# A change to a kernel

A Trainium2 kernel in Tile for eight cores. Each change is traced through the code before it is run; then its result is given, and at the end why.

## The inputs

From the reference program:

~~~python
kernel_name = 'mk_seq_postln_d1_jaxref_r4_6c9aba'
~~~

The reference program's inputs, by name, type and shape, before any split over the cores:

~~~text
L0_attn_x: bfloat16 [1, 4096, 256]
L0_attn_Wq: bfloat16 [256, 256]
L0_attn_bq: bfloat16 [256]
L0_attn_Wk: bfloat16 [256, 64]
L0_attn_bk: bfloat16 [64]
L0_attn_Wv: bfloat16 [256, 64]
L0_attn_bv: bfloat16 [64]
L0_attn_Wo: bfloat16 [256, 256]
L0_attn_bo: bfloat16 [256]
L0_ffn_W_r: bfloat16 [256, 256]
L0_ffn_W_k: bfloat16 [256, 256]
L0_ffn_W_v: bfloat16 [256, 256]
L0_ffn_mu_r: bfloat16 [256]
L0_ffn_mu_k: bfloat16 [256]
~~~

## The kernel

This version passes the check below.

~~~python
from concourse import bass, mybir
from concourse.libnrt import PhysicalAddress, get_dma_mask_from_physical, logical_to_physical_core_id
from concourse.masks import make_identity
BF = mybir.dt.bfloat16
F32 = mybir.dt.float32
ACT = mybir.ActivationFunctionType
ALU = mybir.AluOpType
ENG = mybir.EngineType
NEG = -(2.0**100)
def input_shard_spec():
    return {}
def kernel(tc, ins, outs):
    nc = tc.nc
    x = ins["L0_attn_x"]
    out = outs[0]
    groups = [list(range(8))]
    with (
        tc.sbuf_pool(name="const", bufs=1) as cp,
        tc.sbuf_pool(name="work", bufs=2) as wp,
        tc.psum_pool(name="ps_s", bufs=2) as ps_s,
        tc.psum_pool(name="ps_a", bufs=2) as ps_a,
        tc.psum_pool(name="ps_t", bufs=1) as ps_t,
        tc.psum_pool(name="ps_o", bufs=1) as ps_o,
        tc.manual_schedule(engines={ENG.PE, ENG.Activation, ENG.DVE, ENG.Pool}),
    ):
        braw = cp.tile([1, 320], BF, name="braw")
        brow = cp.tile([128, 704], BF, name="brow")
        x_sb = cp.tile([128, 5, 256], BF, name="x_sb")
        wq = cp.tile([128, 2, 256], BF, name="wq")
        wk = cp.tile([128, 2, 64], BF, name="wk")
        wv = cp.tile([128, 2, 64], BF, name="wv")
        wo = cp.tile([128, 2, 256], BF, name="wo")
        wr = cp.tile([128, 2, 256], BF, name="wr")
        wkf = cp.tile([128, 2, 256], BF, name="wkf")
        wvf = cp.tile([128, 2, 256], BF, name="wvf")
        vm = cp.tile([16, 128], BF, name="vm")
        junk = cp.tile([128, 128], BF, name="junk")
        dummy = cp.tile([128, 1], F32, name="dummy")
        ident = cp.tile([128, 128], BF, name="ident")
        row0 = cp.tile([128, 128], BF, name="row0")
        nhalf = cp.tile([128, 1], F32, name="nhalf")
        gm = cp.tile([128, 4], F32, name="gm")
        mm = cp.tile([128, 64], BF, name="mm")
        mx = cp.tile([128, 64], BF, name="mx")
        lm = cp.tile([128, 2, 128], BF, name="lm")
        lx = cp.tile([128, 2, 128], BF, name="lx")
        tbl = cp.tile([128, 2, 8], F32, name="tbl")
        core = cp.tile([128, 2], F32, name="core")
        wk2 = cp.tile([128, 2, 4, 2, 16], BF, name="wk2")
        wq2 = cp.tile([128, 2, 2, 4, 32], BF, name="wq2")
        xT = cp.tile([128, 2, 640], BF, name="xT")
        kr = cp.tile([128, 640], BF, name="kr")
        k4 = cp.tile([128, 4, 640], BF, name="k4")
        qT = cp.tile([128, 2, 514], BF, name="qT")
        vv = cp.tile([128, 9, 4, 17], BF, name="vv")
        starts = [0, 128, 256, 384, 512, 64, 192, 320, 448]
        muc = cp.tile([128, 8], F32, name="muc")
        o_sb = cp.tile([128, 5, 256], BF, name="o_sb")
        rl = cp.tile([128, 5, 16], F32, name="rl")
        zT = cp.tile([128, 2, 514], BF, name="zT")
        z_sb = cp.tile([128, 5, 256], BF, name="z_sb")
        mine = cp.tile([128, 4, 256], BF, name="mine")
        every = cp.tile([128, 7, 4, 256], BF, name="every")
        outv = out[0].rearrange("(r t p) f -> t p r f", r=8, t=4)
        def kxn(ap):
            return ap.rearrange("(o p) n -> p o n", p=128)
        def xrows(start, n):
            return x[0, bass.ds(start, n), :].rearrange("(t p) c -> p t c", p=128)
        pid = nc.sync.partition_id()
        nc.scalar.dma_start(wk[:], kxn(ins["L0_attn_Wk"][:, :]))
        nc.scalar.dma_start(wq[:], kxn(ins["L0_attn_Wq"][:, :]))
        nc.sync.dma_start(x_sb[:, 1:3, :], xrows(pid * 512, 256))
        nc.sync.dma_start(x_sb[:, 0:1, :], xrows((pid * 512 + 3968) % 4096, 128))
        nc.sync.dma_start(x_sb[:, 3:5, :], xrows(pid * 512 + 256, 256))
        nc.sync.dma_start(wv[:], kxn(ins["L0_attn_Wv"][:, :]))
        nc.sync.dma_start(wkf[:], kxn(ins["L0_ffn_W_k"][:, :]))
        nc.sync.dma_start(wo[:], kxn(ins["L0_attn_Wo"][:, :]))
        nc.sync.dma_start(wr[:], kxn(ins["L0_ffn_W_r"][:, :]))
        nc.sync.dma_start(wvf[:], kxn(ins["L0_ffn_W_v"][:, :]))
        nc.gpsimd.dma_start(braw[:, 0:256], ins["L0_attn_bq"][:].unsqueeze(0))
        nc.gpsimd.dma_start(braw[:, 256:320], ins["L0_attn_bk"][:].unsqueeze(0))
        nc.vector.memset(junk[:], 0.0)
        nc.scalar.activation(dummy[:], junk[:, 0:1], ACT.Exp)
        nc.vector.memset(ident[:], 0.0)
        nc.vector.memset(mm[:], 0.0)
        nc.gpsimd.affine_select(out=ident[:], in_=ident[:], compare_op=ALU.not_equal, fill=1.0,
                                base=0, pattern=[[-1, 128]], channel_multiplier=1)
        for hf in range(2):
            rows = slice(64 * hf, 64 * hf + 64)
            nc.gpsimd.affine_select(out=mm[rows, :], in_=mm[rows, :], compare_op=ALU.is_ge, fill=NEG,
                                    base=0, pattern=[[1, 64]], channel_multiplier=-1)
        nc.vector.memset(brow[:], 0.0)
        nc.vector.memset(row0[:], 0.0)
        nc.vector.memset(row0[0:1, :], 1.0)
        nc.vector.memset(lm[:], 0.0)
        nc.vector.memset(tbl[:], 0.0)
        nc.vector.memset(tbl[:, 0, 0:1], 1.0)
        nc.vector.memset(tbl[:, 1, 1:8], 1.0)
        nc.vector.memset(nhalf[:], -0.5)
        nc.vector.memset(vv[:, :, :, 16:17], 1.0)
        nc.vector.memset(vm[:], 0.0)
        for e in range(2):
            nc.vector.tensor_copy(wk2[:, :, :, e, :], wk[:].rearrange("p o (g d) -> p o g d", g=4))
        for o in range(2):
            nc.vector.tensor_copy(wq2[:, o].rearrange("p j g r -> p g j r"),
                                  wq[:, o, :].rearrange("p (g j r) -> p g j r", g=4, j=2))
        nc.vector.tensor_copy(brow[0:1, 256:384].rearrange("a (g e d) -> a g e d", g=4, e=2),
                              braw[:, 256:320].rearrange("a (g d) -> a g d", g=4).unsqueeze(2).to_broadcast([1, 4, 2, 16]))
        nc.vector.tensor_copy(brow[0:1, 0:256].rearrange("a (j g r) -> a g j r", j=2, g=4),
                              braw[:, 0:256].rearrange("a (g j r) -> a g j r", g=4, j=2))
        ppid = nc.gpsimd.partition_id()
        nc.gpsimd.tensor_copy(core[:], tbl[:, :, bass.ds(ppid, 1)].rearrange("p a b -> p (a b)"))
        nc.gpsimd.dma_start(brow[0:1, 384:448], ins["L0_attn_bv"][:].unsqueeze(0))
        nc.gpsimd.dma_start(vm[0:2, :], ins["L0_ffn_mu_r"][:].rearrange("(o p) -> o p", p=128))
        nc.gpsimd.dma_start(vm[2:4, :], ins["L0_ffn_mu_k"][:].rearrange("(o p) -> o p", p=128))
        nc.gpsimd.dma_start(brow[0:1, 448:704], ins["L0_attn_bo"][:].unsqueeze(0))
        def masks():
            for hf in range(2):
                rows = slice(64 * hf, 64 * hf + 64)
                idr = ident[rows, 64 * hf : 64 * hf + 64]
                nc.vector.tensor_copy(lm[rows, :, 64:128], idr.unsqueeze(1).to_broadcast([64, 2, 64]))
                nc.vector.tensor_copy(lx[rows].rearrange("p a (b c) -> p (a b) c", b=2),
                                      idr.unsqueeze(1).to_broadcast([64, 4, 64]))
            nc.vector.tensor_reduce(gm[:], ident[:].rearrange("p (h i d) -> p i h d", h=2, i=4), axis=mybir.AxisListType.XY,
                                    op=ALU.add)
            nc.vector.tensor_scalar(mx[:], mm[:], -1.0, NEG, op0=ALU.mult, op1=ALU.add)
            for hf in range(2):
                nc.vector.memset(lm[64 * hf : 64 * hf + 1, :, 64:128], 0.0)
                nc.vector.memset(mm[64 * hf : 64 * hf + 1, :], NEG)
            for hf in range(2):
                row = slice(64 * hf, 64 * hf + 1)
                nc.gpsimd.tensor_copy(lm[row, 1, 0:64], core[row, 0:1].to_broadcast([1, 64]))
                nc.gpsimd.tensor_copy(lx[row, 1, :].rearrange("p (b c) -> p b c", b=2)[:, :, 1:64],
                                      core[row, 0:1].unsqueeze(1).to_broadcast([1, 2, 63]))
        filled = []
        po_now = [ps_o.tile([128, 512], F32, name="po", tag="o")]
        def fill(n):
            for i in range(n):
                nc.tensor.matmul(po_now[0][:, 272:512], lhsT=junk[:], rhs=junk[:, 0:1].to_broadcast([128, 240]),
                                 start=not filled, stop=False, skip_group_check=True)
                filled.append(1)
        def columns(dst, src, n):
            pc = ps_a.tile([128, 16], BF, name="pc", tag="a")
            nc.tensor.transpose(pc[:], src[:], ident[0:16, 0:16])
            nc.vector.tensor_copy(dst, pc[:, 0:n])
        def copy(eng, dst, src):
            if eng == "v":
                nc.vector.tensor_copy(dst, src)
            else:
                nc.scalar.copy(dst, src)
        xtp = ps_s.tile([128, 8, 2, 128], BF, name="xtp", tag="s")
        def xt(t):
            for o in range(2):
                nc.tensor.transpose(xtp[:, t, o, :], x_sb[:, t, 128 * o : 128 * o + 128], ident[:])
        def xt_copy(t0, t1, eng):
            for t in range(t0, t1):
                copy(eng, xT[:, :, 128 * t : 128 * t + 128], xtp[:, t])
        def kproj(t0, t1, eng):
            c0, c1 = 128 * t0, 128 * t1
            pk = ps_a.tile([128, 512], F32, name="pk", tag="a")
            for o in range(2):
                nc.tensor.matmul(pk[:, 0 : c1 - c0], lhsT=wk2[:, o].rearrange("p g e d -> p (g e d)"),
                                 rhs=xT[:, o, c0:c1], start=(o == 0), stop=False)
            nc.tensor.matmul(pk[:, 0 : c1 - c0], lhsT=brow[:, 256:384], rhs=row0[:, 0:1].to_broadcast([128, c1 - c0]), start=False, stop=True)
            copy(eng, kr[:, c0:c1], pk[:, 0 : c1 - c0])
        def kmask(t0, t1, which=range(4)):
            c0, c1 = 128 * t0, 128 * t1
            for i in which:
                nc.vector.tensor_scalar(k4[:, i, c0:c1], kr[:, c0:c1], gm[:, i : i + 1], None, op0=ALU.mult)
        def qproj(t0, t1, eng):
            c1 = 128 * t1
            q0 = max(128 * t0, 127)
            n = c1 - q0
            skip = 128 - q0 if q0 < 128 else 0
            two = n <= 256
            pq = None
            for jj in range(2):
                if pq is None or not two:
                    pq = ps_a.tile([128, 512], F32, name="pq", tag="a")
                b = 256 * jj if two else 0
                for o in range(2):
                    nc.tensor.matmul(pq[:, b : b + n], lhsT=wq2[:, o, jj].rearrange("p g r -> p (g r)"),
                                     rhs=xT[:, o, q0:c1], start=(o == 0), stop=False, skip_group_check=True)
                nc.tensor.matmul(pq[:, b : b + n], lhsT=brow[:, 128 * jj : 128 * jj + 128],
                                 rhs=row0[:, 0:1].to_broadcast([128, n]), start=False, stop=True, skip_group_check=True)
                if not two:
                    copy(eng, qT[:, jj, q0 + skip - 128 : c1 - 128], pq[:, skip:n])
            if two:
                pj = pq[:].rearrange("p (j c) -> p j c", j=2)
                copy(eng, qT[:, :, q0 + skip - 128 : c1 - 128], pj[:, :, skip:n])
                if skip:
                    copy("v", qT[:, :, 512:513], pj[:, :, 0:1])
        def vproj(w0, w1):
            pv = ps_a.tile([128, 5, 64], F32, name="pv", tag="a")
            for w in range(w0, w1):
                for o in range(2):
                    nc.tensor.matmul(pv[:, w - w0, :], lhsT=xT[:, o, starts[w] : starts[w] + 128], rhs=wv[:, o, :],
                                     start=(w == w0 and o == 0), stop=False, skip_group_check=True)
            n = w1 - w0
            nc.tensor.matmul(pv[:, 0:n, :], lhsT=row0[:, 0:128], rhs=brow[:, 384:448].unsqueeze(1).to_broadcast([128, n, 64]),
                             start=False, stop=True, skip_group_check=True)
            nc.vector.tensor_copy(vv[:, w0:w1, :, 0:16], pv[:, 0:n, :].rearrange("p w (g d) -> p w g d", g=4))
        def head(v, jj):
            return 4 * (v // 2) + 2 * jj + v % 2
        probs = {}
        def scores(p, kind, fill_n=0):
            s = ps_s.tile([128, 1024], F32, name="s", tag="s")
            if kind == 2:
                l, m = lx[:, 1 if p == 0 else 0, :], mx
            else:
                l, m = lm[:, 1 if p + kind == 0 else 0, :], mm
            for hf in range(2):
                rows = slice(64 * hf, 64 * hf + 64)
                nc.tensor.matmul(s[:, 512 * hf : 512 * hf + 512], lhsT=l[rows],
                                 rhs=m[rows, :].unsqueeze(1).to_broadcast([64, 8, 64]),
                                 start=True, stop=False, skip_group_check=True)
            fill(fill_n)
            for i in range(4):
                for hf in range(2):
                    rows = slice(64 * hf, 64 * hf + 64)
                    c = 512 * hf + 128 * i
                    for par in range(2) if kind == 2 else (kind,):
                        b = 2 * p + par
                        if kind == 2:
                            dst, k0, n = s[64 * par : 64 * par + 64, c : c + 128], 64 * b, 64
                        else:
                            dst, k0, n = s[:, c : c + 128], 64 + 64 * b, 128
                        nc.tensor.matmul(dst, lhsT=k4[rows, i, k0 : k0 + n], rhs=qT[rows, :, 64 * b : 64 * b + 64],
                                         start=False, stop=(i == 3), skip_group_check=True)
            pr = wp.tile([128, 1024], BF, name=f"p{kind}", tag=f"p{kind}")
            nc.scalar.activation(pr[:], s[:], ACT.Exp, scale=0.25)
            probs[p, kind] = pr
        def values_main(p):
            po_now[0] = ps_o.tile([128, 512], F32, name="po", tag="o")
            po = po_now[0][:, 0:272].rearrange("p (h d) -> p h d", h=16)
            probs[p, "o"] = po
            for v in range(8):
                for jj in range(2):
                    c = 128 * v + 64 * jj
                    for par in range(2):
                        win = (5 + p) if par == 0 else p + 1
                        nc.tensor.matmul(po[64 * par : 64 * par + 64, head(v, jj), :], lhsT=probs[p, par][:, c : c + 64],
                                         rhs=vv[:, win, v // 2, :], start=(v == 0 and jj == 0), stop=False,
                                         skip_group_check=True)
        def values_extra(p):
            po = probs[p, "o"]
            for v in range(8):
                for jj in range(2):
                    c = 128 * v + 64 * jj
                    for par in range(2):
                        q = slice(64 * par, 64 * par + 64)
                        nc.tensor.matmul(po[q, head(v, jj), :], lhsT=probs[p, 2][q, c : c + 64], rhs=vv[q, p, v // 2, :],
                                         start=False, stop=(v == 7 and jj == 1), skip_group_check=True)
            normalize(p + 1, po, 128)
        def normalize(t, po, n):
            nc.vector.reciprocal(rl[0:n, t, :], po[0:n, :, 16])
            nc.vector.tensor_tensor(
                o_sb[0:n, t, :].rearrange("p (h d) -> p h d", h=16), po[0:n, :, 0:16],
                rl[0:n, t, :].unsqueeze(2).to_broadcast([n, 16, 16]), op=ALU.mult)
        def scores_halo():
            s = ps_s.tile([128, 2, 512], F32, name="s", tag="s")
            for i in range(4):
                for hf in range(2):
                    rows = slice(64 * hf, 64 * hf + 64)
                    nc.tensor.matmul(s[:, hf, 2 * i : 2 * i + 2], lhsT=k4[rows, i, 0:128], rhs=qT[rows, :, 512:513],
                                     start=(i == 0), stop=(i == 3), skip_group_check=True)
            ph = wp.tile([128, 2, 8], BF, name="ph", tag="ph")
            nc.scalar.activation(ph[:], s[:, :, 0:8], ACT.Exp, scale=0.25)
            probs["halo"] = ph
        def values_halo():
            ph = probs["halo"]
            po_now[0] = ps_o.tile([128, 512], F32, name="po", tag="o")
            po = po_now[0][:, 0:272].rearrange("p (h d) -> p h d", h=16)
            for v in range(8):
                for jj in range(2):
                    c = 2 * (v % 4) + jj
                    nc.tensor.matmul(po[0:1, head(v, jj), :], lhsT=ph[:, v // 4, c : c + 1],
                                     rhs=vv[:, 0, v // 2, :], start=(v == 0 and jj == 0), stop=(v == 7 and jj == 1),
                                     skip_group_check=True)
            normalize(0, po, 1)
        def layernorm(dst, src, n, eng="v"):
            st = wp.tile([128, 6], F32, name="st", tag="st")
            mv = wp.tile([128, 2], F32, name="mv", tag="mv")
            ve = wp.tile([128, 2], F32, name="ve", tag="ve")
            nc.vector.bn_stats(st[0:n, :], src)
            nc.vector.bn_aggr(mv[0:n, :], st[0:n, :])
            nc.vector.tensor_scalar(ve[0:n, 1:2], mv[0:n, 1:2], 1e-5, None, op0=ALU.add)
            nc.gpsimd.tensor_tensor(ve[0:n, 0:1], ve[0:n, 1:2], nhalf[0:n, :], op=ALU.pow)
            if eng == "v":
                return lambda: nc.vector.tensor_scalar(dst, src, mv[0:n, 0:1], ve[0:n, 0:1], op0=ALU.subtract,
                                                       op1=ALU.mult)
            nc.vector.scalar_tensor_tensor(ve[0:n, 1:2], mv[0:n, 0:1], -1.0, ve[0:n, 0:1], op0=ALU.mult, op1=ALU.mult)
            return lambda: nc.scalar.activation(dst, src, ACT.Identity, scale=ve[0:n, 0:1], bias=ve[0:n, 1:2])
        pend = {}
        def rows_of(t):
            return 1 if t == 0 else 128
        def o_transpose(t):
            n = rows_of(t)
            pt = ps_t.tile([128, 2, 128], BF, name="pot", tag="t")
            for o in range(2):
                nc.tensor.transpose(pt[:, o, 0:n], o_sb[0:n, t, 128 * o : 128 * o + 128], ident[0:n, 0:n])
            oT = wp.tile([128, 2, 128], BF, name="oT", tag="oT")
            nc.scalar.copy(oT[:, :, 0:n], pt[:, :, 0:n])
            pend["oT", t] = oT
        def project_out(t):
            n, oT = rows_of(t), pend["oT", t]
            y = ps_a.tile([128, 256], F32, name="y", tag="a")
            xs = slice(127, 128) if t == 0 else slice(0, 128)
            nc.tensor.matmul(y[0:n, :], lhsT=ident[:, xs], rhs=x_sb[:, t, :], start=True, stop=False)
            nc.tensor.matmul(y[0:n, :], lhsT=row0[:, 0:n], rhs=brow[:, 448:704], start=False, stop=False)
            for o in range(2):
                nc.tensor.matmul(y[0:n, :], lhsT=oT[:, o, 0:n], rhs=wo[:, o, :], start=False, stop=(o == 1))
            pend["z", t] = layernorm(z_sb[0:n, t, :], y[0:n, :], n)
        def z_apply(t):
            pend["z", t]()
        def z_transpose(t):
            n = rows_of(t)
            pz = ps_t.tile([128, 2, 128], BF, name="pz", tag="t")
            for o in range(2):
                nc.tensor.transpose(pz[:, o, 0:n], z_sb[0:n, t, 128 * o : 128 * o + 128], ident[0:n, 0:n])
            if t == 0:
                nc.vector.tensor_scalar(zT[:, :, 0:1], pz[:, :, 0:1], core[:, 1:2], None, op0=ALU.mult)
            else:
                nc.vector.tensor_copy(zT[:, :, 128 * t - 127 : 128 * t + 1], pz[:])
        wT = {}
        def ffn_weight(name, eng):
            w = {"r": wr, "k": wkf, "v": wvf}[name]
            pw = ps_a.tile([128, 2, 256], BF, name="pw", tag="a")
            for co in range(2):
                for do in range(2):
                    nc.tensor.transpose(pw[:, co, 128 * do : 128 * do + 128],
                                        w[:, do, 128 * co : 128 * co + 128], ident[:])
            wt = cp.tile([128, 2, 256], BF, name=f"w{name}T")
            if name == "v":
                if eng == "v":
                    nc.vector.tensor_scalar(wt[:], pw[:], 0.5, None, op0=ALU.mult)
                else:
                    nc.scalar.activation(wt[:], pw[:], ACT.Copy, scale=0.5)
            else:
                copy(eng, wt[:], pw[:])
            wT[name] = wt
        def ffn_scale(name, s, eng):
            ws = cp.tile([128, 2, 256], BF, name=f"w{name}T{s}")
            for co in range(2):
                c = 4 * s + (0 if name == "r" else 2) + co
                eng.tensor_scalar(ws[:, co, :], wT[name][:, co, :], muc[:, c : c + 1], None, op0=ALU.mult)
            wT[name, s] = ws
        def zs(t, s, o):
            c = 128 * t - 127 - s
            return zT[:, o, c : c + 128]
        def ffn_k(t):
            pk = ps_t.tile([128, 2, 128], F32, name="pkf", tag="t")
            for m in range(2):
                for s in range(2):
                    for o in range(2):
                        nc.tensor.matmul(pk[:, m, :], lhsT=wT["k", s][:, o, 128 * m : 128 * m + 128], rhs=zs(t, s, o),
                                         start=(m == 0 and s == 0 and o == 0), stop=(m == 1 and s == 1 and o == 1),
                                         skip_group_check=True)
            kl = wp.tile([128, 2, 128], BF, name="kl", tag="kl")
            nc.scalar.activation(kl[:], pk[:], ACT.Relu)
            ka = wp.tile([128, 2, 128], BF, name="ka", tag="ka")
            nc.vector.tensor_tensor(ka[:], kl[:], kl[:], op=ALU.mult)
            pend["ka", t] = ka
        def ffn_r(t):
            pr = ps_a.tile([128, 256], F32, name="pr", tag="a")
            for s in range(2):
                for o in range(2):
                    nc.tensor.matmul(pr[:], lhsT=zs(t, s, o), rhs=wT["r", s][:, o, :],
                                     start=(s == 0 and o == 0), stop=(s == 1 and o == 1))
            th = wp.tile([128, 256], F32, name="th", tag="th")
            nc.scalar.activation(th[:], pr[:], ACT.Tanh, scale=0.5)
            pend["th", t] = th
        def ffn_v(t):
            ka = pend["ka", t]
            pv = ps_a.tile([128, 256], F32, name="pvf", tag="a")
            for m in range(2):
                nc.tensor.matmul(pv[:], lhsT=ka[:, m, :], rhs=wT["v"][:, m, :], start=(m == 0), stop=(m == 1))
            gt = wp.tile([128, 256], F32, name="gt", tag="gt")
            nc.vector.scalar_tensor_tensor(gt[:], pend["th", t][:], 1.0, pv[:], op0=ALU.add, op1=ALU.mult)
            u = wp.tile([128, 256], F32, name="u", tag="u")
            (nc.gpsimd if t < 4 else nc.vector).tensor_tensor(u[:], gt[:], z_sb[:, t, :], op=ALU.add)
            pend["out", t] = layernorm(mine[:, t - 1, :], u[:], 128)
        def out_apply(t):
            pend["out", t]()
        def send(cc, t):
            for arm in tc.SwitchCoreId([ENG.Pool, ENG.SP], n=256):
                rank = arm.logical % 8
                if rank:
                    dst = logical_to_physical_core_id(arm.logical - rank, arm.node_id_4, trn_type="TRN2")
                    pa = PhysicalAddress.from_phys(dst, node_id=arm.node_id_4)
                    cc.remote_dma(every[:, rank - 1, t, :], mine[:, t, :], remote_sem=cc.sems[t], pid=pa.pnc,
                                  routing_id=pa.rid, dma_engine_mask=get_dma_mask_from_physical(arm.pa.phys, dst))
                else:
                    if t == 0:
                        cc.wait_entry_barrier(synchronizes=[every[:]])
                    inc = 0
                    for r in range(1, 8):
                        src = logical_to_physical_core_id(arm.logical + r, arm.node_id_4, trn_type="TRN2")
                        inc += bin(get_dma_mask_from_physical(src, arm.pa.phys)).count("1")
                    cc.wait_inc(cc.sems[t], inc, acquire=[every[:, :, t, :]])
                    nc.sync.dma_start(outv[t][:, 0, :], mine[:, t, :])
                    nc.sync.dma_start(outv[t][:, 1:8, :], every[:, :, t, :])
        fill(14)
        xt(1)
        xt_copy(1, 2, "v")
        xt(0)
        xt_copy(0, 1, "s")
        masks()
        fill(3)
        xt(2)
        xt(3)
        xt(4)
        kproj(0, 2, "s")
        qproj(0, 2, "v")
        kmask(0, 2)
        xt_copy(2, 3, "s")
        xt_copy(3, 4, "s")
        xt_copy(4, 5, "s")
        scores(0, 0, 4)
        kproj(2, 5, "v")
        scores(0, 1)
        qproj(2, 5, "v")
        kmask(2, 5)
        vproj(0, 2)
        vproj(5, 6)
        scores(0, 2)
        values_main(0)
        scores(1, 0)
        vproj(2, 5)
        values_extra(0)
        vproj(6, 9)
        scores(1, 1)
        columns(muc[:, 0:4], vm, 4)
        ffn_weight("r", "s")
        nc.vector.tensor_scalar(muc[:, 4:8], muc[:, 0:4], -1.0, 1.0, op0=ALU.mult, op1=ALU.add)
        o_transpose(1)
        scores(1, 2)
        values_main(1)
        ffn_scale("r", 0, nc.gpsimd)
        ffn_scale("r", 1, nc.vector)
        project_out(1)
        scores(2, 0)
        values_extra(1)
        scores_halo()
        ffn_weight("k", "s")
        scores(2, 1)
        o_transpose(2)
        z_apply(1)
        values_halo()
        ffn_scale("k", 0, nc.vector)
        scores(2, 2)
        z_transpose(1)
        values_main(2)
        project_out(2)
        o_transpose(0)
        scores(3, 0)
        values_extra(2)
        project_out(0)
        ffn_scale("k", 1, nc.vector)
        scores(3, 1)
        z_apply(2)
        o_transpose(3)
        z_apply(0)
        ffn_weight("v", "v")
        scores(3, 2)
        z_transpose(0)
        z_transpose(2)
        values_main(3)
        project_out(3)
        ffn_k(1)
        values_extra(3)
        ffn_r(1)
        z_apply(3)
        o_transpose(4)
        ffn_v(1)
        ffn_k(2)
        z_transpose(3)
        project_out(4)
        ffn_r(2)
        z_apply(4)
        with tc.collective(replica_groups=groups, shared_outs=[every[:]], sems=4) as cc:
            ffn_v(2)
            out_apply(1)
            send(cc, 0)
            ffn_k(3)
            ffn_r(3)
            z_transpose(4)
            out_apply(2)
            send(cc, 1)
            ffn_v(3)
            ffn_k(4)
            ffn_r(4)
            out_apply(3)
            send(cc, 2)
            ffn_v(4)
            out_apply(4)
            send(cc, 3)
~~~

## The check

Each version is built for the chip and then run in the instruction-level simulator with its race detector on. The run must end, and the outputs must be finite and agree with the reference within bounds. A version can fail by a data race, a semaphore race, a deadlock, NaN or inf, wrong values, a read of memory that it has not written, or a refusal by the build. The simulator fills memory that was never written with NaN and refuses most reads of bytes that still belong to an earlier tile. Tile gives a tile its slot at its first write; tiles of one tag take their slots in the order in which the code first writes them, while other ready work may be reordered; a deadlock over slots is found when the kernel is built. The race detector takes semaphore waits and drains, with what follows from them, as order. Queue order serves between TensorE's matmuls and transposes, except in the row-tile case below; on another engine it does not order a compute instruction's write after an earlier compute instruction's read, whatever the distance. It also counts as data races, when nothing orders them, two engines on one PSUM bank and 32-partition quadrant, reads included; two matmuls from different row tiles of one tiling mode into one bank and quadrant; and two Pool instructions in which different Q7 cores both read or both write the same 16 partitions, the cores being counted from each operand's start partition. A wait on an engine's compute instruction covers its earlier compute instructions. Most reads of SBUF or PSUM bytes last written under another tensor's name are refused, padding included.

## Change 1, to the kernel above

~~~diff
--- before.py
+++ after.py
@@ -1,3 +1,4 @@
+import itertools
 from concourse import bass, mybir
 from concourse.libnrt import PhysicalAddress, get_dma_mask_from_physical, logical_to_physical_core_id
 from concourse.masks import make_identity
@@ -18,9 +19,8 @@
         tc.sbuf_pool(name="const", bufs=1) as cp,
         tc.sbuf_pool(name="work", bufs=2) as wp,
         tc.psum_pool(name="ps_s", bufs=2) as ps_s,
-        tc.psum_pool(name="ps_a", bufs=2) as ps_a,
-        tc.psum_pool(name="ps_t", bufs=1) as ps_t,
         tc.psum_pool(name="ps_o", bufs=1) as ps_o,
+        tc.psum_pool(name="ps_a", bufs=3) as ps_a,
         tc.manual_schedule(engines={ENG.PE, ENG.Activation, ENG.DVE, ENG.Pool}),
     ):
         braw = cp.tile([1, 320], BF, name="braw")
@@ -52,11 +52,11 @@
         kr = cp.tile([128, 640], BF, name="kr")
         k4 = cp.tile([128, 4, 640], BF, name="k4")
         qT = cp.tile([128, 2, 514], BF, name="qT")
-        vv = cp.tile([128, 9, 4, 17], BF, name="vv")
+        vv = cp.tile([128, 9, 4, 32], BF, name="vv")
         starts = [0, 128, 256, 384, 512, 64, 192, 320, 448]
         muc = cp.tile([128, 8], F32, name="muc")
+        rl = cp.tile([128, 5, 16], F32, name="rl")
         o_sb = cp.tile([128, 5, 256], BF, name="o_sb")
-        rl = cp.tile([128, 5, 16], F32, name="rl")
         zT = cp.tile([128, 2, 514], BF, name="zT")
         z_sb = cp.tile([128, 5, 256], BF, name="z_sb")
         mine = cp.tile([128, 4, 256], BF, name="mine")
@@ -74,7 +74,10 @@
         nc.sync.dma_start(x_sb[:, 3:5, :], xrows(pid * 512 + 256, 256))
         nc.sync.dma_start(wv[:], kxn(ins["L0_attn_Wv"][:, :]))
         nc.sync.dma_start(wkf[:], kxn(ins["L0_ffn_W_k"][:, :]))
-        nc.sync.dma_start(wo[:], kxn(ins["L0_attn_Wo"][:, :]))
+        for e in range(2):
+            for jj in range(2):
+                nc.sync.dma_start(wo[64 * jj : 64 * jj + 64, e, :],
+                                  ins["L0_attn_Wo"].rearrange("(g j e d) n -> j e g d n", g=4, j=2, e=2)[jj, e])
         nc.sync.dma_start(wr[:], kxn(ins["L0_ffn_W_r"][:, :]))
         nc.sync.dma_start(wvf[:], kxn(ins["L0_ffn_W_v"][:, :]))
         nc.gpsimd.dma_start(braw[:, 0:256], ins["L0_attn_bq"][:].unsqueeze(0))
@@ -97,7 +100,7 @@
         nc.vector.memset(tbl[:, 0, 0:1], 1.0)
         nc.vector.memset(tbl[:, 1, 1:8], 1.0)
         nc.vector.memset(nhalf[:], -0.5)
-        nc.vector.memset(vv[:, :, :, 16:17], 1.0)
+        nc.vector.memset(vv[:, :, :, 16:32], 1.0)
         nc.vector.memset(vm[:], 0.0)
         for e in range(2):
             nc.vector.tensor_copy(wk2[:, :, :, e, :], wk[:].rearrange("p o (g d) -> p o g d", g=4))
@@ -114,6 +117,8 @@
         nc.gpsimd.dma_start(vm[0:2, :], ins["L0_ffn_mu_r"][:].rearrange("(o p) -> o p", p=128))
         nc.gpsimd.dma_start(vm[2:4, :], ins["L0_ffn_mu_k"][:].rearrange("(o p) -> o p", p=128))
         nc.gpsimd.dma_start(brow[0:1, 448:704], ins["L0_attn_bo"][:].unsqueeze(0))
+        def part(shape, dtype=F32):
+            return ps_a.tile([128] + shape, dtype, name="part", tag="a")
         def masks():
             for hf in range(2):
                 rows = slice(64 * hf, 64 * hf + 64)
@@ -132,15 +137,13 @@
                 nc.gpsimd.tensor_copy(lm[row, 1, 0:64], core[row, 0:1].to_broadcast([1, 64]))
                 nc.gpsimd.tensor_copy(lx[row, 1, :].rearrange("p (b c) -> p b c", b=2)[:, :, 1:64],
                                       core[row, 0:1].unsqueeze(1).to_broadcast([1, 2, 63]))
-        filled = []
-        po_now = [ps_o.tile([128, 512], F32, name="po", tag="o")]
-        def fill(n):
+        xtp_f32 = ps_s.tile([128, 1024], F32, name="xtp", tag="s")
+        xtp = xtp_f32[:, 0:768].bitcast(BF).rearrange("p (t o c) -> p t o c", t=6, o=2)
+        def warm(n):
             for i in range(n):
-                nc.tensor.matmul(po_now[0][:, 272:512], lhsT=junk[:], rhs=junk[:, 0:1].to_broadcast([128, 240]),
-                                 start=not filled, stop=False, skip_group_check=True)
-                filled.append(1)
+                nc.tensor.matmul(xtp_f32[:, 768:1024], lhsT=junk[:], rhs=junk[:, 0:1].to_broadcast([128, 256]), start=True, stop=True)
         def columns(dst, src, n):
-            pc = ps_a.tile([128, 16], BF, name="pc", tag="a")
+            pc = part([16], BF)
             nc.tensor.transpose(pc[:], src[:], ident[0:16, 0:16])
             nc.vector.tensor_copy(dst, pc[:, 0:n])
         def copy(eng, dst, src):
@@ -148,7 +151,6 @@
                 nc.vector.tensor_copy(dst, src)
             else:
                 nc.scalar.copy(dst, src)
-        xtp = ps_s.tile([128, 8, 2, 128], BF, name="xtp", tag="s")
         def xt(t):
             for o in range(2):
                 nc.tensor.transpose(xtp[:, t, o, :], x_sb[:, t, 128 * o : 128 * o + 128], ident[:])
@@ -157,7 +159,7 @@
                 copy(eng, xT[:, :, 128 * t : 128 * t + 128], xtp[:, t])
         def kproj(t0, t1, eng):
             c0, c1 = 128 * t0, 128 * t1
-            pk = ps_a.tile([128, 512], F32, name="pk", tag="a")
+            pk = part([256], F32)
             for o in range(2):
                 nc.tensor.matmul(pk[:, 0 : c1 - c0], lhsT=wk2[:, o].rearrange("p g e d -> p (g e d)"),
                                  rhs=xT[:, o, c0:c1], start=(o == 0), stop=False)
@@ -167,31 +169,20 @@
             c0, c1 = 128 * t0, 128 * t1
             for i in which:
                 nc.vector.tensor_scalar(k4[:, i, c0:c1], kr[:, c0:c1], gm[:, i : i + 1], None, op0=ALU.mult)
-        def qproj(t0, t1, eng):
-            c1 = 128 * t1
-            q0 = max(128 * t0, 127)
-            n = c1 - q0
-            skip = 128 - q0 if q0 < 128 else 0
-            two = n <= 256
-            pq = None
+        def qproj(t, eng):
+            n = 1 if t == 0 else 128
+            q0 = 127 if t == 0 else 128 * t
+            d0 = 512 if t == 0 else q0 - 128
+            pq = part([2, 128], F32)
             for jj in range(2):
-                if pq is None or not two:
-                    pq = ps_a.tile([128, 512], F32, name="pq", tag="a")
-                b = 256 * jj if two else 0
                 for o in range(2):
-                    nc.tensor.matmul(pq[:, b : b + n], lhsT=wq2[:, o, jj].rearrange("p g r -> p (g r)"),
-                                     rhs=xT[:, o, q0:c1], start=(o == 0), stop=False, skip_group_check=True)
-                nc.tensor.matmul(pq[:, b : b + n], lhsT=brow[:, 128 * jj : 128 * jj + 128],
-                                 rhs=row0[:, 0:1].to_broadcast([128, n]), start=False, stop=True, skip_group_check=True)
-                if not two:
-                    copy(eng, qT[:, jj, q0 + skip - 128 : c1 - 128], pq[:, skip:n])
-            if two:
-                pj = pq[:].rearrange("p (j c) -> p j c", j=2)
-                copy(eng, qT[:, :, q0 + skip - 128 : c1 - 128], pj[:, :, skip:n])
-                if skip:
-                    copy("v", qT[:, :, 512:513], pj[:, :, 0:1])
+                    nc.tensor.matmul(pq[:, jj, 0:n], lhsT=wq2[:, o, jj].rearrange("p g r -> p (g r)"),
+                                     rhs=xT[:, o, q0 : q0 + n], start=(jj == 0 and o == 0), stop=False, skip_group_check=True)
+                nc.tensor.matmul(pq[:, jj, 0:n], lhsT=brow[:, 128 * jj : 128 * jj + 128],
+                                 rhs=row0[:, 0:1].to_broadcast([128, n]), start=False, stop=(jj == 1), skip_group_check=True)
+            copy(eng, qT[:, :, d0 : d0 + n], pq[:, :, 0:n])
         def vproj(w0, w1):
-            pv = ps_a.tile([128, 5, 64], F32, name="pv", tag="a")
+            pv = part([4, 64], F32)
             for w in range(w0, w1):
                 for o in range(2):
                     nc.tensor.matmul(pv[:, w - w0, :], lhsT=xT[:, o, starts[w] : starts[w] + 128], rhs=wv[:, o, :],
@@ -203,18 +194,19 @@
         def head(v, jj):
             return 4 * (v // 2) + 2 * jj + v % 2
         probs = {}
+        ids = itertools.count()
+        pend = {}
         def scores(p, kind, fill_n=0):
             s = ps_s.tile([128, 1024], F32, name="s", tag="s")
             if kind == 2:
                 l, m = lx[:, 1 if p == 0 else 0, :], mx
             else:
                 l, m = lm[:, 1 if p + kind == 0 else 0, :], mm
-            for hf in range(2):
+            for hf in list(range(2)) * (fill_n + 1):
                 rows = slice(64 * hf, 64 * hf + 64)
                 nc.tensor.matmul(s[:, 512 * hf : 512 * hf + 512], lhsT=l[rows],
                                  rhs=m[rows, :].unsqueeze(1).to_broadcast([64, 8, 64]),
                                  start=True, stop=False, skip_group_check=True)
-            fill(fill_n)
             for i in range(4):
                 for hf in range(2):
                     rows = slice(64 * hf, 64 * hf + 64)
@@ -230,33 +222,37 @@
             pr = wp.tile([128, 1024], BF, name=f"p{kind}", tag=f"p{kind}")
             nc.scalar.activation(pr[:], s[:], ACT.Exp, scale=0.25)
             probs[p, kind] = pr
-        def values_main(p):
-            po_now[0] = ps_o.tile([128, 512], F32, name="po", tag="o")
-            po = po_now[0][:, 0:272].rearrange("p (h d) -> p h d", h=16)
-            probs[p, "o"] = po
-            for v in range(8):
-                for jj in range(2):
-                    c = 128 * v + 64 * jj
-                    for par in range(2):
-                        win = (5 + p) if par == 0 else p + 1
-                        nc.tensor.matmul(po[64 * par : 64 * par + 64, head(v, jj), :], lhsT=probs[p, par][:, c : c + 64],
-                                         rhs=vv[:, win, v // 2, :], start=(v == 0 and jj == 0), stop=False,
-                                         skip_group_check=True)
-        def values_extra(p):
-            po = probs[p, "o"]
-            for v in range(8):
-                for jj in range(2):
-                    c = 128 * v + 64 * jj
-                    for par in range(2):
-                        q = slice(64 * par, 64 * par + 64)
-                        nc.tensor.matmul(po[q, head(v, jj), :], lhsT=probs[p, 2][q, c : c + 64], rhs=vv[q, p, v // 2, :],
-                                         start=False, stop=(v == 7 and jj == 1), skip_group_check=True)
-            normalize(p + 1, po, 128)
-        def normalize(t, po, n):
-            nc.vector.reciprocal(rl[0:n, t, :], po[0:n, :, 16])
-            nc.vector.tensor_tensor(
-                o_sb[0:n, t, :].rearrange("p (h d) -> p h d", h=16), po[0:n, :, 0:16],
-                rl[0:n, t, :].unsqueeze(2).to_broadcast([n, 16, 16]), op=ALU.mult)
+        def pcols(g):
+            c = 512 * (g // 2) + 256 * (g % 2)
+            return slice(c, c + 256)
+        def values(p):
+            po = ps_o.tile([128, 2, 256], F32, name="po", tag="o")
+            probs["o"] = po
+            for par in range(2):
+                win = (5 + p) if par == 0 else p + 1
+                q = slice(64 * par, 64 * par + 64)
+                for g in range(4):
+                    nc.tensor.matmul(po[32 * g : 32 * g + 32, par, :], lhsT=vv[:, win, g, :],
+                                     rhs=probs[p, par][:, pcols(g)], start=(par == 0), stop=False, skip_group_check=True)
+                for g in range(4):
+                    nc.tensor.matmul(po[32 * g : 32 * g + 32, par, :], lhsT=vv[q, p, g, :],
+                                     rhs=probs[p, 2][q, pcols(g)], start=False, stop=(par == 1), skip_group_check=True)
+        def values_out(t, eng):
+            n = 1 if t == 0 else 64
+            a = 1 if t == 0 else 2
+            oT = cp.tile([128, 4, 2, 64], BF, name=f"oT{next(ids)}")
+            copy(eng, oT[:, :, 0:a, 0:n].rearrange("p f a q -> p a f q"),
+                 probs["o"][:, 0:a, 0 : 4 * n].rearrange("p a (f q) -> p a f q", f=4))
+            pend["oT", t] = oT
+        def normalize(t):
+            n, oT = rows_of(t), pend["oT", t]
+            pt = part([16, 32], BF)
+            for f in range(4):
+                nc.tensor.transpose(pt[0:n, 4 * f : 4 * f + 4, :].rearrange("p g d -> p (g d)"),
+                                    oT[:, f].rearrange("p a q -> p (a q)")[:, 0:n], ident[:])
+            nc.vector.reciprocal(rl[0:n, t, :], pt[0:n, :, 16])
+            nc.vector.tensor_tensor(o_sb[0:n, t, :].rearrange("p (h d) -> p h d", h=16), pt[0:n, :, 0:16],
+                                    rl[0:n, t, :].unsqueeze(2).to_broadcast([n, 16, 16]), op=ALU.mult)
         def scores_halo():
             s = ps_s.tile([128, 2, 512], F32, name="s", tag="s")
             for i in range(4):
@@ -269,19 +265,16 @@
             probs["halo"] = ph
         def values_halo():
             ph = probs["halo"]
-            po_now[0] = ps_o.tile([128, 512], F32, name="po", tag="o")
-            po = po_now[0][:, 0:272].rearrange("p (h d) -> p h d", h=16)
-            for v in range(8):
-                for jj in range(2):
-                    c = 2 * (v % 4) + jj
-                    nc.tensor.matmul(po[0:1, head(v, jj), :], lhsT=ph[:, v // 4, c : c + 1],
-                                     rhs=vv[:, 0, v // 2, :], start=(v == 0 and jj == 0), stop=(v == 7 and jj == 1),
-                                     skip_group_check=True)
-            normalize(0, po, 1)
+            po = ps_o.tile([128, 2, 256], F32, name="po", tag="o")
+            probs["o"] = po
+            for g in range(4):
+                c = 4 * (g % 2)
+                nc.tensor.matmul(po[32 * g : 32 * g + 32, 0, 0:4], lhsT=vv[:, 0, g, :], rhs=ph[:, g // 2, c : c + 4],
+                                 start=True, stop=True, skip_group_check=True)
         def layernorm(dst, src, n, eng="v"):
-            st = wp.tile([128, 6], F32, name="st", tag="st")
-            mv = wp.tile([128, 2], F32, name="mv", tag="mv")
-            ve = wp.tile([128, 2], F32, name="ve", tag="ve")
+            st = cp.tile([128, 6], F32, name=f"st{next(ids)}")
+            mv = cp.tile([128, 2], F32, name=f"mv{next(ids)}")
+            ve = cp.tile([128, 2], F32, name=f"ve{next(ids)}")
             nc.vector.bn_stats(st[0:n, :], src)
             nc.vector.bn_aggr(mv[0:n, :], st[0:n, :])
             nc.vector.tensor_scalar(ve[0:n, 1:2], mv[0:n, 1:2], 1e-5, None, op0=ALU.add)
@@ -291,20 +284,19 @@
                                                        op1=ALU.mult)
             nc.vector.scalar_tensor_tensor(ve[0:n, 1:2], mv[0:n, 0:1], -1.0, ve[0:n, 0:1], op0=ALU.mult, op1=ALU.mult)
             return lambda: nc.scalar.activation(dst, src, ACT.Identity, scale=ve[0:n, 0:1], bias=ve[0:n, 1:2])
-        pend = {}
         def rows_of(t):
             return 1 if t == 0 else 128
-        def o_transpose(t):
+        def o_transpose(t, eng):
             n = rows_of(t)
-            pt = ps_t.tile([128, 2, 128], BF, name="pot", tag="t")
+            pt = part([2, 128], BF)
             for o in range(2):
                 nc.tensor.transpose(pt[:, o, 0:n], o_sb[0:n, t, 128 * o : 128 * o + 128], ident[0:n, 0:n])
-            oT = wp.tile([128, 2, 128], BF, name="oT", tag="oT")
-            nc.scalar.copy(oT[:, :, 0:n], pt[:, :, 0:n])
-            pend["oT", t] = oT
+            oT = cp.tile([128, 2, 128], BF, name=f"oTn{next(ids)}")
+            copy(eng, oT[:, :, 0:n], pt[:, :, 0:n])
+            pend["oTn", t] = oT
         def project_out(t):
-            n, oT = rows_of(t), pend["oT", t]
-            y = ps_a.tile([128, 256], F32, name="y", tag="a")
+            n, oT = rows_of(t), pend["oTn", t]
+            y = part([256])
             xs = slice(127, 128) if t == 0 else slice(0, 128)
             nc.tensor.matmul(y[0:n, :], lhsT=ident[:, xs], rhs=x_sb[:, t, :], start=True, stop=False)
             nc.tensor.matmul(y[0:n, :], lhsT=row0[:, 0:n], rhs=brow[:, 448:704], start=False, stop=False)
@@ -315,7 +307,7 @@
             pend["z", t]()
         def z_transpose(t):
             n = rows_of(t)
-            pz = ps_t.tile([128, 2, 128], BF, name="pz", tag="t")
+            pz = part([2, 128], BF)
             for o in range(2):
                 nc.tensor.transpose(pz[:, o, 0:n], z_sb[0:n, t, 128 * o : 128 * o + 128], ident[0:n, 0:n])
             if t == 0:
@@ -325,7 +317,7 @@
         wT = {}
         def ffn_weight(name, eng):
             w = {"r": wr, "k": wkf, "v": wvf}[name]
-            pw = ps_a.tile([128, 2, 256], BF, name="pw", tag="a")
+            pw = part([2, 256], BF)
             for co in range(2):
                 for do in range(2):
                     nc.tensor.transpose(pw[:, co, 128 * do : 128 * do + 128],
@@ -349,35 +341,35 @@
             c = 128 * t - 127 - s
             return zT[:, o, c : c + 128]
         def ffn_k(t):
-            pk = ps_t.tile([128, 2, 128], F32, name="pkf", tag="t")
+            pk = part([2, 128], F32)
             for m in range(2):
                 for s in range(2):
                     for o in range(2):
                         nc.tensor.matmul(pk[:, m, :], lhsT=wT["k", s][:, o, 128 * m : 128 * m + 128], rhs=zs(t, s, o),
                                          start=(m == 0 and s == 0 and o == 0), stop=(m == 1 and s == 1 and o == 1),
                                          skip_group_check=True)
-            kl = wp.tile([128, 2, 128], BF, name="kl", tag="kl")
+            kl = cp.tile([128, 2, 128], BF, name=f"kl{next(ids)}")
             nc.scalar.activation(kl[:], pk[:], ACT.Relu)
-            ka = wp.tile([128, 2, 128], BF, name="ka", tag="ka")
+            ka = cp.tile([128, 2, 128], BF, name=f"ka{next(ids)}")
             nc.vector.tensor_tensor(ka[:], kl[:], kl[:], op=ALU.mult)
             pend["ka", t] = ka
         def ffn_r(t):
-            pr = ps_a.tile([128, 256], F32, name="pr", tag="a")
+            pr = part([256], F32)
             for s in range(2):
                 for o in range(2):
                     nc.tensor.matmul(pr[:], lhsT=zs(t, s, o), rhs=wT["r", s][:, o, :],
                                      start=(s == 0 and o == 0), stop=(s == 1 and o == 1))
-            th = wp.tile([128, 256], F32, name="th", tag="th")
+            th = cp.tile([128, 256], F32, name=f"th{next(ids)}")
             nc.scalar.activation(th[:], pr[:], ACT.Tanh, scale=0.5)
             pend["th", t] = th
         def ffn_v(t):
             ka = pend["ka", t]
-            pv = ps_a.tile([128, 256], F32, name="pvf", tag="a")
+            pv = part([256], F32)
             for m in range(2):
                 nc.tensor.matmul(pv[:], lhsT=ka[:, m, :], rhs=wT["v"][:, m, :], start=(m == 0), stop=(m == 1))
-            gt = wp.tile([128, 256], F32, name="gt", tag="gt")
+            gt = cp.tile([128, 256], F32, name=f"gt{next(ids)}")
             nc.vector.scalar_tensor_tensor(gt[:], pend["th", t][:], 1.0, pv[:], op0=ALU.add, op1=ALU.mult)
-            u = wp.tile([128, 256], F32, name="u", tag="u")
+            u = cp.tile([128, 256], F32, name=f"u{next(ids)}")
             (nc.gpsimd if t < 4 else nc.vector).tensor_tensor(u[:], gt[:], z_sb[:, t, :], op=ALU.add)
             pend["out", t] = layernorm(mine[:, t - 1, :], u[:], 128)
         def out_apply(t):
@@ -400,98 +392,111 @@
                     cc.wait_inc(cc.sems[t], inc, acquire=[every[:, :, t, :]])
                     nc.sync.dma_start(outv[t][:, 0, :], mine[:, t, :])
                     nc.sync.dma_start(outv[t][:, 1:8, :], every[:, :, t, :])
-        fill(14)
+        warm(14)
         xt(1)
         xt_copy(1, 2, "v")
         xt(0)
         xt_copy(0, 1, "s")
         masks()
-        fill(3)
+        warm(3)
         xt(2)
         xt(3)
         xt(4)
         kproj(0, 2, "s")
-        qproj(0, 2, "v")
+        qproj(1, "v")
         kmask(0, 2)
         xt_copy(2, 3, "s")
         xt_copy(3, 4, "s")
         xt_copy(4, 5, "s")
         scores(0, 0, 4)
-        kproj(2, 5, "v")
+        kproj(2, 4, "v")
+        qproj(2, "v")
+        kmask(2, 4)
         scores(0, 1)
-        qproj(2, 5, "v")
-        kmask(2, 5)
         vproj(0, 2)
         vproj(5, 6)
         scores(0, 2)
-        values_main(0)
+        columns(muc[:, 0:4], vm, 4)
+        nc.vector.tensor_scalar(muc[:, 4:8], muc[:, 0:4], -1.0, 1.0, op0=ALU.mult, op1=ALU.add)
+        ffn_weight("r", "v")
         scores(1, 0)
-        vproj(2, 5)
-        values_extra(0)
-        vproj(6, 9)
+        values(0)
+        values_out(1, "v")
+        qproj(0, "v")
+        ffn_scale("r", 0, nc.gpsimd)
+        vproj(2, 3)
+        vproj(6, 7)
+        normalize(1)
         scores(1, 1)
-        columns(muc[:, 0:4], vm, 4)
-        ffn_weight("r", "s")
-        nc.vector.tensor_scalar(muc[:, 4:8], muc[:, 0:4], -1.0, 1.0, op0=ALU.mult, op1=ALU.add)
-        o_transpose(1)
+        kproj(4, 5, "v")
+        qproj(3, "v")
+        kmask(4, 5)
+        o_transpose(1, "s")
         scores(1, 2)
-        values_main(1)
-        ffn_scale("r", 0, nc.gpsimd)
+        project_out(1)
+        vproj(3, 5)
+        vproj(7, 9)
         ffn_scale("r", 1, nc.vector)
-        project_out(1)
         scores(2, 0)
-        values_extra(1)
+        values(1)
+        values_out(2, "v")
+        z_apply(1)
         scores_halo()
-        ffn_weight("k", "s")
+        qproj(4, "v")
+        normalize(2)
         scores(2, 1)
-        o_transpose(2)
-        z_apply(1)
+        z_transpose(1)
         values_halo()
+        values_out(0, "s")
+        ffn_weight("k", "v")
+        o_transpose(2, "s")
+        normalize(0)
+        scores(2, 2)
+        project_out(2)
         ffn_scale("k", 0, nc.vector)
-        scores(2, 2)
-        z_transpose(1)
-        values_main(2)
-        project_out(2)
-        o_transpose(0)
+        o_transpose(0, "s")
         scores(3, 0)
-        values_extra(2)
+        values(2)
+        values_out(3, "v")
         project_out(0)
         ffn_scale("k", 1, nc.vector)
+        z_apply(2)
+        normalize(3)
         scores(3, 1)
-        z_apply(2)
-        o_transpose(3)
+        z_transpose(2)
+        ffn_weight("v", "s")
         z_apply(0)
-        ffn_weight("v", "v")
+        o_transpose(3, "s")
         scores(3, 2)
         z_transpose(0)
-        z_transpose(2)
-        values_main(3)
         project_out(3)
+        ffn_k(2)
         ffn_k(1)
-        values_extra(3)
+        values(3)
+        values_out(4, "v")
         ffn_r(1)
+        ffn_v(1)
+        normalize(4)
         z_apply(3)
-        o_transpose(4)
-        ffn_v(1)
-        ffn_k(2)
+        ffn_r(2)
+        o_transpose(4, "s")
         z_transpose(3)
-        project_out(4)
-        ffn_r(2)
-        z_apply(4)
         with tc.collective(replica_groups=groups, shared_outs=[every[:]], sems=4) as cc:
             ffn_v(2)
+            project_out(4)
             out_apply(1)
             send(cc, 0)
             ffn_k(3)
             ffn_r(3)
+            z_apply(4)
+            out_apply(2)
+            ffn_v(3)
+            send(cc, 1)
             z_transpose(4)
-            out_apply(2)
-            send(cc, 1)
-            ffn_v(3)
             ffn_k(4)
             ffn_r(4)
             out_apply(3)
+            ffn_v(4)
             send(cc, 2)
-            ffn_v(4)
             out_apply(4)
             send(cc, 3)
~~~

### Trace

1. The hunks in order.
- `import itertools`.
- Pools: `ps_a` goes to 3 bufs, `ps_t` is dropped, `ps_o` stays at 1.
- `vv` widens from 17 to 32 columns per group; `rl` moves before `o_sb`.
- `wo` is loaded by four DMAs in permuted row order, and the `vv` memset covers 16:32.
- `part` makes every tag "a" PSUM tile.
- `fill` becomes `warm`, writing spare columns of `xtp_f32`.
- `kproj`, `qproj` and `vproj` use smaller tiles; `qproj` takes one block.
- `scores` repeats its mask matmuls in place of `fill`.
- `values`, `values_out` and `normalize` compute attention output transposed; the halo does likewise.
- `layernorm`, `o_transpose` and the FFN move scratch tiles into `cp` under unique names.
- The main order is rearranged.

2. PSUM space. A score tile is 1024 fp32 = 4096 bytes = 2 banks, two of them give 4. `ps_o` holds 2*256*4 = 2048 bytes = 1 bank. `ps_a` has 3 slots; its largest parts are `[2,128]`, `[256]` and `[4,64]` in F32, and `[2,256]` and `[16,32]` in BF, 1024 bytes each: 1 bank. The sum is 4 + 1 + 3 = 8 banks, exactly full.

3. `xtp_f32[:, 0:768].bitcast(BF)` gives 1536 bf16 = 6*2*128. Block t starts at byte 512t: blocks 0 to 3 in the first bank, block 4 at the start of the second. `warm` writes fp32 768:1024, bytes 1024 to 2047 of the second bank. Block 4 ends at byte 512 of it, so nothing overlaps. Its `start=True` clears bits only, and these bf16 transposes never accumulate. Copies read blocks 0 to 4, each written by `xt`. It is one tensor, so Tile's same-bank tracking separates PE from the two readers.

4. Repeated masks: `for hf in list(range(2)) * (fill_n + 1)` with 4 gives ten matmuls. Rows 0:64 always target bank 0 of the tile and rows 64:128 bank 1. Each has `start=True`, so the last mask overwrites the former, and every later score matmul in a bank comes from the same row half. No row-tile clash here.

5. Projections. `qproj(1)` writes qT 0:128; `qproj(4)` writes 384:512; `qproj(0)` has n=1, q0=127, d0=512. Within a tile only jj=0, o=0 starts; jj=1 columns find cleared bits and overwrite. Scores of p need `qproj(p+1)`: 2 precedes `scores(1, 0)`, 3 precedes `scores(2, 0)`, 4 precedes `scores(3, 0)`, 0 precedes `scores_halo`.
Keys: p=0 reaches 256, covered by `kmask(0, 2)`; p=1 and 2 reach at most 512, covered by `kmask(2, 4)`; p=3 reaches 640, covered by `kmask(4, 5)`. Values: p uses windows p, p+1 and 5+p. `vproj(2, 3)` and `(6, 7)` come after `values(0)` and before `values(1)`, which needs 6, 2, 1. `values(2)` needs 7, 3, 2, given by `(7, 9)`, `(3, 5)` and `(2, 3)`. `values(3)` needs 8, 4, 3. All present.

6. Index algebra. A score column is 128v + 64jj + q with v = 2g + e; `pcols(g)` = 256g to 256g+256. So f = 2e + jj within the group. `po` holds d at partition 32g + d. `normalize` transposes f to slots 4f + g, so `o_sb` columns run (e, jj, g, d). `o_transpose` chunk o is e, with partition 64jj + 16g + d. `wo[64 * jj : 64 * jj + 64, e, :]` is taken from rows (g j e d) at fixed j, e, that is head 4g + 2jj + e, which equals the old `head(v, jj)`. Halo columns 4(g%2) + 2e + jj give the same f. Permutation consistent.

7. Written bytes. `vv` columns 16:32 are ones, so slot 16 of each group is the sum. For t=0 `oT` is written only at a=0, q=0, and `[:, 0:1]` reads just that. For t>0 all of 4x2x64 is written. The reciprocal reads bf16 PSUM on VectorE, which may read any dtype there. The product takes one PSUM input and one SBUF input, legal. Rounding sums to bf16 costs well under a percent before the residual and layer norm.

8. Accumulation flags in `values`. At par=0 `start=True` for group g clears its quadrant over the whole bank. At par=1 `start=False` meets clear bits in columns 256:512 and overwrites. M=32 matches a quadrant exactly, so the four groups do not disturb one another.

9. Row tiles in `values`. `lhsT=vv[q, p, g, :]` has 64 rows: par=0 rows 0:64, par=1 rows 64:128, both into quadrant g of the one `po` bank. Can these two be in flight together? The Trainium skill, on PSUM, says two row tiles of one tiling mode into one bank and quadrant collide, and order is up to software. The issue order for g=0 is main par 0 (128 rows), extra rows 0:64, main par 1 (128 rows), extra rows 64:128. The par 1 main occupies both row halves, writes the same bank and quadrant, and is of another mode. By the check's rule queue order serves from the first extra to this main and from the main to the second extra, which places one extra before the other. The suspicion closes on that chain, for each g alike; a detector comparing the pair without the chain would report it.

10. Slots of tag "a". Can a held `y` starve PE? `y` lives from `project_out` to `z_apply`. y2 and y0 overlap, but only `o_transpose(0)` allocates while y2 alone is live, and only `ffn_scale` lies between `project_out(0)` and `z_apply(2)`. y3 spans `ffn_k(2)`, `ffn_k(1)`, `ffn_r(1)`, `ffn_v(1)` and `normalize(4)`; each part is released by its own ACT or DVE reader, leaving two slots to turn over. y4 spans `ffn_k(3)` and `ffn_r(3)`. Slots come from a free pool, so no cycle forms.

11. Other slots. `po` has one slot: each `values` or `values_halo` is followed by its `values_out` before the next. `probs` tags have two slots; `scores(2, 0)` follows `values(0)`, and later reuses keep that spacing. Scratch tiles in `cp` are unique by `next(ids)`, so their reuse hazards vanish. SBUF growth is about 25 KiB on a modest total.

12. The `wo` DMA. The destination is [64, 256], the source [4, 16, 256]: equal element counts and order, (g d) against 64 partitions. Does the builder accept unequal ranks? The builder's own check is not visible. The destination takes partitions from dim 0.

13. FFN and sends. `ffn_k(2)` reads zT 128:257, given by `z_transpose(1)` and `(2)`; `ffn_k(1)` reads 0:129 after `z_transpose(0)`. `z_apply(4)` precedes `z_transpose(4)`, which precedes `ffn_k(4)`. Each `send(cc, t)` follows `out_apply(t + 1)`, itself after `ffn_v(t + 1)`. Entry barrier and semaphore counts are untouched.

14. Weighing. No certain fault was found. The riskiest access is the second 64-row matmul into a `po` quadrant already written by the other row half, ordered by the 128-row matmul `lhsT=vv[:, win, g, :]` of par 1 between them. The second risk is the unequal rank of the `wo` DMA. The forecast is a pass, with a data race as the main alternative.

Verdict before the run: it passes the check (chance of passing: 66 in 100).

### Result

The version failed with a data race.

~~~text
concourse.bass_interp.WorkerRaceCondition: Worker process crashed during simulation: 1 (exit code 1), 2 (exit code 1), 3 (exit code 1), 4 (exit code 1), 5 (exit code 1), 6 (exit code 1), 7 (exit code 1), 8 (exit code 1)
Worker 1 raised bass_rust.PsumBankConflict: PSUM bank conflict (core 0): PE WRITE(po_373) and the earlier PE WRITE(po_373) both use PSUM bank 4, partitions 0-31, and nothing orders them: the earlier instruction is PE instruction #238 and engine PE is only synchronized with PE instructions through #198. PSUM collision: two Tensor Engine matmuls from different row tiles (stationary operands at SBUF partitions 0 and 64, tiling mode 64x32) write the same PSUM bank quadrant (partitions 0-31 and 0-31) without ordering. The PE array runs different row tiles of one tiling mode concurrently; on trn2 th [cut]
Prior Instruction I-378 :  PE Matmult wait:S[Activation_88]>=9 out=[dt.float32@po_373_set:[[512, 32], [1, 256]]] in=[dt.bfloat16@p2_347_set:[[1024, 64], [1, 256]], dt.bfloat16@vv_140_set:[[1152, 64], [1, 32]]] start_tensor_calc=False stop_tensor_calc=False tile_size=(64, 32) tile_position=(0, 0) ldweights=False  layer=timed_kernel
Current Instruction I-386 :  PE Matmult out=[dt.float32@po_373_set+256:[[512, 32], [1, 256]]] in=[dt.bfloat16@p2_347_set+65536:[[1024, 64], [1, 256]], dt.bfloat16@vv_140_set+73728:[[1152, 64], [1, 32]]] start_tensor_calc=False stop_tensor_calc=True tile_size=(64, 32) tile_position=(64, 0) ldweights=False  layer=timed_kernel
Prior Instruction Traceback:
File "kernel.py", line 423, in kernel
values(0)
File "kernel.py", line 238, in values
nc.tensor.matmul(po[32 * g : 32 * g + 32, par, :], lhsT=vv[q, p, g, :],
~~~

## Trying a fix

Step 9 names the pair but wrongly dismisses it. The earlier write, I-378 (PE #238), is `values(0)`'s par 0 extra at `tile_position=(0, 0)`. I-386 is the par 1 extra at `(64, 0)`, 256 columns on. Both write bank 4, partitions 0-31. PE is synchronized only through #198, so the 128-row matmul between them supplies no counted order; the message is cut after "on trn2 th". The change set this off by giving both key halves output quadrant g, with `par` only a column offset in one bank. The repair tried here separates the halves' banks: one fp32 bank per `par`. `scores` already separates `hf` by bank. The two-bank `po` needs a bank from `ps_a`, since all eight are taken. The halo shares the tag and takes the same shape.

~~~diff
--- before.py
+++ after.py
@@ -21,5 +21,5 @@
         tc.psum_pool(name="ps_s", bufs=2) as ps_s,
         tc.psum_pool(name="ps_o", bufs=1) as ps_o,
-        tc.psum_pool(name="ps_a", bufs=3) as ps_a,
+        tc.psum_pool(name="ps_a", bufs=2) as ps_a,
         tc.manual_schedule(engines={ENG.PE, ENG.Activation, ENG.DVE, ENG.Pool}),
     ):
@@ -227,5 +227,5 @@
             return slice(c, c + 256)
         def values(p):
-            po = ps_o.tile([128, 2, 256], F32, name="po", tag="o")
+            po = ps_o.tile([128, 2, 512], F32, name="po", tag="o")
             probs["o"] = po
             for par in range(2):
@@ -233,9 +233,9 @@
                 q = slice(64 * par, 64 * par + 64)
                 for g in range(4):
-                    nc.tensor.matmul(po[32 * g : 32 * g + 32, par, :], lhsT=vv[:, win, g, :],
-                                     rhs=probs[p, par][:, pcols(g)], start=(par == 0), stop=False, skip_group_check=True)
+                    nc.tensor.matmul(po[32 * g : 32 * g + 32, par, 0:256], lhsT=vv[:, win, g, :],
+                                     rhs=probs[p, par][:, pcols(g)], start=True, stop=False, skip_group_check=True)
                 for g in range(4):
-                    nc.tensor.matmul(po[32 * g : 32 * g + 32, par, :], lhsT=vv[q, p, g, :],
-                                     rhs=probs[p, 2][q, pcols(g)], start=False, stop=(par == 1), skip_group_check=True)
+                    nc.tensor.matmul(po[32 * g : 32 * g + 32, par, 0:256], lhsT=vv[q, p, g, :],
+                                     rhs=probs[p, 2][q, pcols(g)], start=False, stop=True, skip_group_check=True)
         def values_out(t, eng):
             n = 1 if t == 0 else 64
@@ -266,5 +266,5 @@
         def values_halo():
             ph = probs["halo"]
-            po = ps_o.tile([128, 2, 256], F32, name="po", tag="o")
+            po = ps_o.tile([128, 2, 512], F32, name="po", tag="o")
             probs["o"] = po
             for g in range(4):
~~~

Rows 0:64 and 64:128 now write different banks of `po`. Each bank opens with its own `start=True`, so stale bits cannot enter. PSUM stays at 4 + 2 + 2 = 8 banks. The new risk is two slots of tag "a": `y` 2 and `y` 0 fill both, but no part is allocated before `z_apply(2)`, and every other held `y` leaves one slot turning over. A later fault in the permuted output path could still have been hidden. Chance of passing: 80 in 100.

The patched version passed the check.

The run confirms that giving each `par` its own bank of `po` and leaving tag "a" two slots passes; it does not prove any hunk alone, and the patched version was not run on a chip. It cures the fault, since the two row tiles of `values` no longer share a bank, with no order added among the matmuls. It gives up the third `ps_a` slot that the change had added. The printed code shows no other such pair.

## Why change 1 failed

The rule that decides the case is the check's own: queue order serves between TensorE instructions except across row tiles, and two matmuls from different row tiles of one tiling mode that write one bank and quadrant count as a race unless a wait or an explicit drain orders them. A full-row matmul issued between them adds no counted order. The extras for g=1 to 3 have the same form as the reported pair and likely fail alike.

What protected these lines before the change was the output address. The kernel's `values_extra` also used half-row operands but wrote `po[q, head(v, jj), :]`, so each row half had its own quadrants.

The Trainium skill, on PSUM, measures real collisions for such pairs overlapping in time. Whether these two overlap on a chip, with full-row matmuls between them, is not settled.

The trace in hindsight. Step 9 found the exact pair and bank, then closed it wrongly: "By the check's rule queue order serves from the first extra to this main and from the main to the second extra, which places one extra before the other." The transitive step was assumed. The rule printed in the check excepts row tiles, and the Trainium skill leaves synchronisation between them to software; the report shows that an intervening matmul of another mode does not supply it in this check. Step 9 itself admitted that "a detector comparing the pair without the chain would report it". Step 14 repeated the false order with "ordered by the 128-row matmul", and its forecast of a pass rested on it.

Step 4 had made the right test for `scores`, where each row half has its own bank; the patched version brings `values` to that form.

Step 11's "about 25 KiB" counts only the new tiles and the wider `vv`; less the old `wp` buffers for `oT`, `kl`, `ka`, `th`, `gt` and `u`, the net is nearer 16 KiB before padding. Nothing turns on it.

To carry over. When a matmul's output is re-laid so that partitions no longer follow the stationary operand's row half, check every bank and quadrant for writes from two row tiles of one tiling mode that no wait or explicit drain orders, and do not count a full-row matmul between them as the order this check requires.
